# A change to a kernel

A Trainium2 kernel in raw Bass. Each change is traced through the code before it is run; then its result is given, and at the end why.

## The inputs

From the reference program:

~~~python
kernel_name = 'mk_seq_preln_d1_jaxref_r4_d279df'
_drawn_inputs = setup_inputs
def setup_inputs(seed: int=0):
    np.random.seed(seed)
    _w = jnp.asarray
    def _L0_attn_setup():
        import jax, jax.numpy as jnp
        import numpy as np
        N_HEADS = 16
        def _rope_tables(C, d_head):
            i = jnp.arange(d_head // 2, dtype=jnp.float32)
            theta = jnp.power(10000.0, -2.0 * (i - 1.0) / d_head)
            ang = jnp.arange(C, dtype=jnp.float32)[:, None] * theta[None, :]
            return (jnp.cos(ang), jnp.sin(ang))
        def _rotate(t, cos, sin):
            te, to = (t[..., 0::2], t[..., 1::2])
            re = te * cos - to * sin
            ro = te * sin + to * cos
            return jnp.stack([re, ro], axis=-1).reshape(t.shape)
        key = jax.random.key(seed)
        k1, k2, k3 = jax.random.split(key, 3)
        B, C, D = (2, 512, 256)
        x = jax.random.normal(k1, (B, C, D), dtype=jnp.float32)
        Wqkv = jax.random.normal(k2, (D, 3 * D), dtype=jnp.float32) * 0.02
        Wout = jax.random.normal(k3, (D, D), dtype=jnp.float32) * 0.02
        bout = jnp.zeros((D,), dtype=jnp.float32)
        return {'x': x, 'Wqkv': Wqkv, 'Wout': Wout, 'bout': bout}
    _L0_attn_in = _L0_attn_setup()
    def _L0_ffn_setup():
        import jax, jax.numpy as jnp
        import numpy as np
        D_MODEL = 256
        EXPERT_DIM = 128
        N_EXPERTS = 8
        TOP_K = 2
        def _sq_relu(h):
            return jnp.square(jax.nn.relu(h))
        key = jax.random.key(seed)
        ks = jax.random.split(key, 6)
        s = 0.02
        x = jax.random.normal(ks[0], (2, 512, D_MODEL), dtype=jnp.float32)
        Ws1 = jax.random.normal(ks[1], (D_MODEL, EXPERT_DIM), dtype=jnp.float32) * s
        Ws2 = jax.random.normal(ks[2], (EXPERT_DIM, D_MODEL), dtype=jnp.float32) * s
        W1 = jax.random.normal(ks[3], (N_EXPERTS, D_MODEL, EXPERT_DIM), dtype=jnp.float32) * s
        W2 = jax.random.normal(ks[4], (N_EXPERTS, EXPERT_DIM, D_MODEL), dtype=jnp.float32) * s
        Wr = jax.random.normal(ks[5], (D_MODEL, N_EXPERTS), dtype=jnp.float32) * s
        return {'x': x, 'Ws1': Ws1, 'Ws2': Ws2, 'W1': W1, 'W2': W2, 'Wr': Wr}
    _L0_ffn_in = _L0_ffn_setup()
    _d = {'L0_attn_x': _L0_attn_in['x'], 'L0_attn_Wqkv': _L0_attn_in['Wqkv'], 'L0_attn_Wout': _L0_attn_in['Wout'], 'L0_attn_bout': _L0_attn_in['bout'], 'L0_ffn_Ws1': _L0_ffn_in['Ws1'], 'L0_ffn_Ws2': _L0_ffn_in['Ws2'], 'L0_ffn_W1': _L0_ffn_in['W1'], 'L0_ffn_W2': _L0_ffn_in['W2'], 'L0_ffn_Wr': _L0_ffn_in['Wr']}
    _x0 = _d['L0_attn_x']
    _d['L0_attn_x'] = jax.random.normal(jax.random.fold_in(jax.random.key(seed), 1), (8, 1024, 256), dtype=_x0.dtype)
    del _x0
    return _d
def setup_inputs(seed=0):
    import zlib
    import numpy as np
    out = dict(_drawn_inputs(seed))
    spreads = {'L0_attn_bout': (0.0, 0.1)}
    factors = {}
    for name, (base, spread) in spreads.items():
        noise = np.random.default_rng([zlib.crc32(name.encode()), seed]).standard_normal(out[name].shape)
        drawn = base * np.exp(spread * noise) if base else spread * noise
        out[name] = jnp.asarray(drawn.astype(out[name].dtype))
    for name, factor in factors.items():
        out[name] = (out[name] * factor).astype(out[name].dtype)
    return out
~~~

## The kernel

This version passes the check below. Parts that the changes do not touch are left out, as marked.

~~~python
import concourse.bass as bass
from concourse import mybir
from contextlib import ExitStack
import numpy as np
F32 = mybir.dt.float32
BF16 = mybir.dt.bfloat16
I32 = mybir.dt.int32
ALU = mybir.AluOpType
ACT = mybir.ActivationFunctionType
AXIS_X = mybir.AxisListType.X
B, C, D = 8, 1024, 256
H, DH = 16, 16
HG = 4
G = H // HG
P = 128
NB = C // P
KC = D // P
E, F = 8, 128
HALF = C // 2
PARTS, TERMS = 3, 6
# ... lines 21 to 23 left out
RING = 3
CHUNKS = [
# ... lines 26 to 44 left out
PV_AT = {8: (0, 0), 10: (0, 1), 18: (1, 0), 20: (1, 1), 30: (2, 0), 31: (2, 1), 32: (2, 2),
         40: (3, 1), 42: (3, 0), 43: (3, 2), 47: (4, 0), 49: (4, 1)}
PV_LAST = {10, 20, 32, 43, 49}
# ... lines 48 to 73 stand in the diff
    return not (last and (kind == "xt" or kind == "qk" and g == G - 1))
def block(nc, x, w_qkv, w_out, b_out, ws1, ws2, w1, w2, wr, cos_in, sin_in, out):
    x_v = x.rearrange("b (n p) d -> b p n d", p=P)
    out_v = out.rearrange("b (n p) d -> b p n d", p=P)
    scratch = nc.dram_tensor("qk_parts", (2, PARTS, 2, DH * HG, C), BF16, kind="Internal").ap()
    with ExitStack() as ctx:
        def sb(name, shape, dt=F32):
            return ctx.enter_context(nc.sbuf_tensor(name, shape, dt))
        def ps(name, shape):
            return ctx.enter_context(nc.psum_tensor(name, shape, F32))
        def sem(name):
            return ctx.enter_context(nc.semaphore(name))
# ... lines 86 to 92 stand in the diff
        x_mid = sb("x_mid", [P, NB, D])
        y_sb = sb("y_sb", [P, 2, C])
        w_qk = sb("w_qk", [P, KC, G, P])
        swap = sb("swap", [P, P], BF16)
        w_v = sb("w_v", [P, KC, D])
        w_o = sb("w_o", [P, 2, D])
        ws1_sb = sb("ws1_sb", [P, KC, F])
        ws2_sb = sb("ws2_sb", [P, D])
        wr_sb = sb("wr_sb", [P, KC, E])
        cos_sb = sb("cos_sb", [P, C])
        sin_sb = sb("sin_sb", [P, C])
# ... lines 104 to 106 left out
        parts = sb("parts", [P, 2, PARTS, HALF], BF16)
        rest = sb("rest", [P, HALF])
        rot = sb("rot", [P, HALF])
        den = sb("den", [P, 2, NB, HG])
        rden = sb("rden", [P, NB, 2, HG])
        spread = [rest[:, :], rot[:, :]]
        stats = sb("stats", [P, NB, 6])
        mean_var = sb("mean_var", [P, 2, NB, 2])
        rstd = sb("rstd", [P, 2, NB])
# ... lines 116 to 122 stand in the diff
        gap = sb("gap", [P, NB])
        gap_exp = sb("gap_exp", [P, NB])
        weight = sb("weight", [P, NB])
        prob = sb("prob", [P, NB, E])
        routed = sb("routed", [1, 1])
        routed_i = sb("routed_i", [1, 1], I32)
# ... lines 129 to 138 stand in the diff
        stage_free = sem("stage_free")
        x_loaded = sem("x_loaded")
        plain_sent = sem("plain_sent")
        rot_sent = sem("rot_sent")
        stacked = [sem("stacked0"), sem("stacked1")]
        out_sent = sem("out_sent")
        scores_ready = sem("scores_ready")
        exp_done = sem("exp_done")
        masked = sem("masked")
        chunk_used = sem("chunk_used")
        y_ready = sem("y_ready")
        y_taken = sem("y_taken")
        spread_ready = sem("spread_ready")
        den_used = sem("den_used")
        full = {k: sem(f"{k}_full") for k in TILES}
        taken = {k: sem(f"{k}_taken") for k in TILES}
        xn_ready = sem("xn_ready")
        xn2_ready = sem("xn2_ready")
        middle_ready = sem("middle_ready")
        low_ready = sem("low_ready")
        x_acc_used = sem("x_acc_used")
        x_copied = sem("x_copied")
        gap_ready = sem("gap_ready")
        gap_exped = sem("gap_exped")
        weight_ready = sem("weight_ready")
        hidden_ready = sem("hidden_ready")
# ... lines 165 to 171 stand in the diff
        def at1(b, per, k):
# ... lines 173 to 178 stand in the diff
        @program.sync
        def _(sp):
            sp.dma_start(stage, w_qkv.rearrange("(k p) n -> p k n", p=P)[:, :, 0:2 * D]).then_inc(loaded, 16)
            sp.dma_start(x_in[:, :, :], x_v[0]).then_inc(x_loaded, 16)
            sp.dma_start(w_v[:, :, :], w_qkv.rearrange("(k p) n -> p k n", p=P)[:, :, 2 * D:3 * D]).then_inc(loaded, 16)
            sp.dma_start(cos_sb[:, :], cos_in).then_inc(loaded, 16)
            sp.dma_start(sin_sb[:, :], sin_in).then_inc(loaded, 16)
            wo_v = w_out.rearrange("(p a j d) n -> a j d p n", p=2, a=2, j=HG)
            for a in range(2):
                for j in range(HG):
                    sp.dma_start(w_o[32 * j + DH * a:32 * j + DH * (a + 1), :, :], wo_v[a, j]).then_inc(loaded, 16)
            sp.dma_start(bias[:, :], b_out.rearrange("(a n) -> a n", a=1).to_broadcast([P, D])).then_inc(loaded, 16)
            sp.dma_start(ws1_sb[:, :, :], ws1.rearrange("(k p) f -> p k f", p=P)).then_inc(loaded, 16)
            sp.dma_start(ws2_sb[:, :], ws2).then_inc(loaded, 16)
            sp.dma_start(wr_sb[:, :, :], wr.rearrange("(k p) e -> p k e", p=P)).then_inc(loaded, 16)
            def send_parts(b, g, outs=None):
                parity = g % 2
                if not (isinstance(b, int) and b == 0 and g == 0):
                    sp.wait_ge(stacked[1 - parity], at(b, 2 * 12 * 16, (g + parity) // 2 * 12 * 16))
                    sp.sem_inc(held["sp"], 1)
                for half in range(2):
                    for kind, sent in ((0, plain_sent), (1, rot_sent)):
                        sp.wait_ge(low_ready, at(b, 16, 4 * g + 2 * half + kind + 1))
                        sp.sem_inc(held["sp"], 1)
                        sp.dma_start(scratch[kind, :, :, :, half * HALF:(half + 1) * HALF].rearrange("c s r t -> (s r) c t"),
                                     parts[:, kind, :, :]).then_inc(sent, 16)
                    if outs is not None:
                        send_out(outs, half)
                if not (isinstance(b, int) and b == 0 and g < 2):
                    sp.wait_ge(scores_ready, at(b, G * NSTEP, (g - 1) * NSTEP))
                    sp.sem_inc(held["sp"], 1)
                for kind, sent in ((0, plain_sent), (1, rot_sent)):
                    sp.wait_ge(sent, at(b, 8 * 16, 2 * 16 * (g + 1)))
                    sp.sem_inc(held["sp"], 1)
                    src = scratch[kind].rearrange("c s (d h) t -> c s d (h t)", h=HG)
                    for side_no, runs in ((0, [(0, 1), (0, 1), (0, 1), (1, 1), (1, 1), (2, 1)]),
                                          (1, [(0, 3), (0, 2), (0, 1)])):
                        row = 0
                        if side_no == 0:
                            for part, copies in ((0, 3), (1, 2), (2, 1)):
# ... lines 219 to 221 left out
                                sp.dma_start(stack[row:row + copies * DH, parity, kind, 0, :], s).then_inc(stacked[parity], 16)
                                row += copies * DH
                        else:
                            for first, n in runs:
                                sp.dma_start(stack[row:row + n * DH, parity, kind, 1, :],
                                             src[0:n, 1]).then_inc(stacked[parity], 16)
                                row += n * DH
            def batch(b, first, last):
                for g in range(G):
# ... lines 231 to 234 left out
                    if g == 1 and not last:
                        sp.wait_ge(x_copied, at(b, 1, 1))
                        sp.sem_inc(held["sp"], 1)
                        sp.dma_start(x_in[:, :, :], x_v[b + 1]).then_inc(x_loaded, 16)
                if not first:
# ... lines 240 to 248 stand in the diff
            with sp.Fori(1, B - 1) as b:
                batch(b, False, False)
            batch(B - 1, False, True)
            for g in range(G):
                send_out(B - 1, g)
            sp.wait_ge(out_sent, at1(B, 16 * G, 0))
        @program.gpsimd
        def _(pool):
            nc.gpsimd.memset(ones[:, :], 1.0).then_inc(consts, 1)
            nc.gpsimd.memset(ident[:, :], 0.0).then_inc(consts, 1)
            nc.gpsimd.memset(swap[:, :], 0.0).then_inc(consts, 1)
# ... lines 260 to 268 left out
            def mask(b, g, c):
                for j in range(HG):
                    step = LAST_STEP[c] - (HG - 1 - j if c < 4 else 1 - j // 2)
                    pool.wait_ge(exp_done, at(b, G * NSTEP, g * NSTEP + step + 1))
# ... lines 273 to 328 left out
        def _(act):
# ... lines 330 to 335 left out
            def act_step(b, first, g, s, step):
                n = g * NSTEP + s
                act.wait_ge(scores_ready, at(b, G * NSTEP, n + 1))
                src = score_tile(n)
# ... lines 340 to 365 left out
        def _(pe):
            pe.wait_ge(loaded, 16 * LOADS)
            pe.wait_ge(consts, 7)
            def scores_step(b, first, g, s, step):
# ... lines 370 to 372 left out
                elif not first:
                    user = max(m for m in range(G * NSTEP) if m % RING == n)
                    pe.wait_ge(exp_done, at(b - 1, G * NSTEP, user + 1))
# ... lines 376 to 378 left out
                if step[0] == "den":
                    _, j, i = step
                    for half in range(2):
                        mm = nc.tensor.matmul(tile[:, half * HALF:(half + 1) * HALF], q[:, j, i * P:(i + 1) * P],
                                              k[:, j, half * HALF:(half + 1) * HALF], start=True, stop=True)
                else:
                    _, c, j = step
                    for h in ((j,) if c < 4 else (j, j + 1)):
                        for bank, col, i, q0, n in CHUNKS[c]:
                            col += (bank + h - j) * HALF
                            mm = nc.tensor.matmul(tile[:, col:col + n], k[:, h, i * P:(i + 1) * P], q[:, h, q0:q0 + n],
                                                  start=True, stop=True)
                mm.then_inc(scores_ready, 1)
            def heads_step(b, first, g, s):
                c, piece = PV_AT[s]
                bank, col, i, q0, n = CHUNKS[c][piece]
                col += bank * HALF
                if s in Y_FIRST and not (first and g == 0 and Y_FIRST[s] == 0):
                    pe.wait_ge(y_taken, at(b, 2 * G, 2 * g + Y_FIRST[s]))
                if g == 0:
                    pe.wait_ge(taken["v"], at(b, 4, i // 2 + 1))
                if c in MASKS:
                    done = sum(m for k, m in MASKS.items() if k <= c)
                    pe.wait_ge(masked, at(b, G * MASKS_UNIT, g * MASKS_UNIT + done))
                else:
                    pe.wait_ge(exp_done, at(b, G * NSTEP, g * NSTEP + LAST_STEP[c] + 1))
                o0 = q0 % HALF
                for j in range(HG):
                    h = g * HG + j
                    mm = nc.tensor.matmul(y_ps[32 * j:32 * j + 32, o0:o0 + n], v_sb[:, i, h, :, :],
                                          probs[:, (5 * g + c) % 2, j, col:col + n], start=s in Y_FIRST, stop=s in Y_LAST,
                                          tile_position=(0, 32 * j), skip_group_check=True)
                if s in PV_LAST:
                    mm.then_inc(chunk_used, 1)
                elif s in Y_LAST:
                    mm.then_inc(y_ready, 1)
            def v_tile(b, t, i):
                for k in range(KC):
                    mm = nc.tensor.matmul(side[:, i * D:(i + 1) * D], xnt[:, k, (2 * t + i) * P:(2 * t + i + 1) * P],
# ... lines 418 to 470 stand in the diff
                else:
# ... lines 472 to 487 stand in the diff
                pe.wait_ge(routed_ready, at(b, 1, 1))
                pe.sem_inc(held["pe"], 1)
                count = pe.value_load(routed_i[0:1, 0:1], min_val=0, max_val=C)
                with pe.If(count > 0):
                    with pe.Fori(0, E) as e:
                        base = at1(b, TILES["gen"], 0) + e * 12
                        pe.wait_ge(expert_loaded, at(b, 32 * E, 32) + e * 32)
                        pe.sem_inc(held["pe"], 1)
                        for pair in range(4):
                            pe.wait_ge(gate_ready, at(b, 4 * E, pair + 1) + e * 4)
                            pe.wait_ge(taken["gen"], base + 3 * pair)
                            for i in range(2):
                                mm = nc.tensor.transpose(side[:, i * P:(i + 1) * P], gate[:, i * P:(i + 1) * P], ident[:, :])
                            mm.then_inc(full["gen"], 1)
                            pe.wait_ge(taken["gen"], base + (3 * pair + 1))
                            for k in range(KC):
                                mm = nc.tensor.matmul(side[:, 0:2 * P], w1_now[:, k, :], xn2t[:, k, 2 * pair * P:2 * (pair + 1) * P],
                                                      start=k == 0, stop=k == KC - 1)
                            mm.then_inc(full["gen"], 1)
                            pe.wait_ge(taken["gen"], base + (3 * pair + 2))
                            for i in range(2):
                                mm = nc.tensor.matmul(side[:, i * D:(i + 1) * D], hidden[:, i * P:(i + 1) * P], w2_now[:, :],
                                                      start=True, stop=True)
                            mm.then_inc(full["gen"], 1)
                with pe.Else():
                    pe.sem_inc(full["gen"], TILES["gen"])
            def tile_of(b, g, kind, t):
                if kind == "qk":
                    return (b, 4 * (g + 1) + t) if g < G - 1 else (b + 1, t)
                if kind in ("norm", "acc"):
                    pair = PAIR_OF[g]
                    return b - pair, TILES[kind] // 2 * pair + t
                return (b if kind == "v" else b + 1 if kind == "xt" else b - 1), t
            def side_step(b, first, last, g, s, before):
# ... lines 522 to 528 left out
                if not second:
                    for k0, b0, n0 in before:
                        pe.wait_ge(taken[k0], (at1 if k0 in ("ffn", "gen") else at)(b0, TILES[k0], n0 + 1))
# ... lines 532 to 548 left out
            def batch(b, first, last):
                before = [("qk", b, 3)] + ([] if first else [("ffn", b - 2, TILES["ffn"] - 1)])
                for g in range(G):
                    parity = g % 2
                    pe.wait_ge(stacked[parity], at(b, 2 * 12 * 16, (g // 2 + 1) * 12 * 16))
                    for s, step in enumerate(STEPS):
# ... lines 555 to 558 left out
                        if (g, s) == BRANCH and not first:
                            for k0, b0, n0 in before:
                                pe.wait_ge(taken[k0], at(b0, TILES[k0], n0 + 1))
                            experts(b - 1)
# ... lines 563 to 608 stand in the diff
                dve.drain()
            def inverse_root(n, var, result):
                v, a, y = (r[:, 0:n] for r in root)
                nc.vector.tensor_scalar(v, var, EPS, None, ALU.add)
                settle()
                nc.vector.tensor_scalar(a.bitcast(I32), v.bitcast(I32), 1, None, ALU.logical_shift_right)
                settle()
                nc.vector.tensor_scalar(y.bitcast(I32), a.bitcast(I32), -1.0, float(0x5f3759df), ALU.mult, ALU.add)
                settle()
                for i in range(3):
                    nc.vector.scalar_tensor_tensor(a, y, -0.5, y, ALU.mult, ALU.mult)
                    settle()
                    nc.vector.tensor_tensor(a, a, v, ALU.mult)
# ... lines 622 to 630 stand in the diff
                settle()
                inverse_root(NB, mean_var[:, which, :, 1], rstd[:, which, :])
# ... lines 633 to 639 stand in the diff
                if t == 0 and not first:
# ... lines 641 to 658 stand in the diff
                if low_before is not None:
                    dve.wait_ge(low_ready, low_before)
                nc.vector.tensor_tensor(rest[:, :], src, parts[:, kind, 0, :], ALU.subtract)
# ... lines 662 to 680 stand in the diff
                    split(1, rot[:, :], None)
                    middle(1)
            def reciprocals(b, g):
                dve.wait_ge(exp_done, at(b, G * NSTEP, (g + 1) * NSTEP))
# ... lines 685 to 695 left out
            def take_y(b, g, t):
                if t == 0:
                    dve.wait_ge(y_ready, at(b, G, g + 1))
                else:
                    dve.wait_ge(chunk_used, at(b, 5 * G, 5 * (g + 1)))
                y = y_sb[:, g // 2, (1 - t) * HALF:(2 - t) * HALF]
                if g % 2 == 0:
                    nc.vector.tensor_copy(y, y_ps[:, :]).then_inc(y_taken, 1)
# ... lines 704 to 730 stand in the diff
                elif t in (1, 3):
                    blocks = slice(t // 2 * NB // 2, (t // 2 + 1) * NB // 2)
                    nc.vector.tensor_copy(logits[:, blocks, :], side[:, 0:NB // 2 * E].rearrange("p (i e) -> p i e", e=E)
                                          ).then_inc(taken["route"], 1)
                else:
                    nc.vector.tensor_reduce(routed[:, :], side[0:1, 0:NB], AXIS_X, ALU.add).then_inc(taken["route"], 1)
                    settle()
                    nc.vector.tensor_copy(routed_i[:, :], routed[:, :]).then_inc(routed_ready, 1)
                if t == 3:
                    settle()
                    for i in range(NB):
                        nc.vector.max(top[:, i, :], logits[:, i, :])
                    settle()
                    nc.vector.tensor_tensor(gap[:, :], top[:, :, 1], top[:, :, 0], ALU.subtract).then_inc(gap_ready, 1)
            def route(b):
                dve.wait_ge(gap_exped, at(b, 1, 1))
                nc.vector.tensor_scalar(weight[:, :], gap_exp[:, :], 1.0, None, ALU.add)
                settle()
# ... lines 749 to 766 stand in the diff
                count = dve.value_load(routed_i[0:1, 0:1], min_val=0, max_val=C)
                with dve.If(count > 0):
                    for i in range(NB):
                        nc.vector.tensor_scalar(prob[:, i, :], logits[:, i, :], top[:, i, 0:1], weight[:, i:i + 1],
                                                ALU.is_equal, ALU.mult)
                    settle()
                    with dve.Fori(0, E) as e:
                        base = at(b, TILES["gen"], 0) + e * 12
                        for pair in range(4):
                            for i in range(2):
                                last = nc.vector.tensor_copy(gate[:, i * P:(i + 1) * P],
                                                             prob[:, 2 * pair + i, bass.ds(e, 1)].to_broadcast([P, P]))
                            last.then_inc(gate_ready, 1)
                            settle()
                            dve.wait_ge(full["gen"], base + (3 * pair + 1))
# ... lines 782 to 794 stand in the diff
                    dve.sem_inc(taken["gen"], TILES["gen"])
                    dve.sem_inc(gate_ready, 4 * E)
                settle()
            def batch(b, first, last):
                for g in range(G):
                    b0, g0 = (b, g - 1) if g else (b - 1, G - 1)
                    for s in range(NSTEP):
# ... lines 802 to 804 left out
                        if kind == "norm" and t == 0:
                            if g == 2:
                                reciprocals(b0, g0)
                            spread_reciprocals(at(b, 16, 12 if g == 1 else 16))
# ... lines 809 to 821 stand in the diff
                            v_tile(b, first, t)
                        elif kind == "xt":
                            xt_tile(b + 1, t)
                        elif kind == "qk":
                            b1, g1 = (b, g + 1) if g < G - 1 else (b + 1, 0)
# ... lines 827 to 842 left out
            dve.sem_inc(taken["ffn"], 1)
            dve.sem_inc(taken["gen"], 1)
            dve.wait_ge(loaded, 16 * LOADS)
            for k in range(KC):
                for g in range(G):
                    for a in range(2):
                        src = stage[:, k, a * D + g * HG * DH:a * D + (g + 1) * HG * DH].rearrange("p (h d) -> p d h", d=DH)
                        dst = w_qk[:, k, g, a * HG * DH:(a + 1) * HG * DH].rearrange("p (d h) -> p d h", h=HG)
                        last = nc.vector.tensor_copy(dst, src)
            last.then_inc(weights_ready, 1)
            dve.wait_ge(weights_ready, 1)
# ... lines 854 to 865 stand in the diff
            batch(B - 1, False, True)
            last_b = B - 1
# ... lines 868 to 887 stand in the diff
    i = np.arange(DH // 2, dtype=np.float32)
    theta = np.power(np.float32(10000.0), np.float32(-2.0) * (i - np.float32(1.0)) / np.float32(DH))
    angle = np.arange(C, dtype=np.float32)[None, :] * theta[:, None]
    d = (np.arange(P) % (DH * HG)) // HG
# ... lines 892 to 912 left out
~~~

## The check

Each version is built for the chip and then run in the instruction-level simulator with its race detector on. The run must end, and the outputs must be finite and agree with the reference within bounds. A version can fail by a data race, a semaphore race, a deadlock, NaN or inf, wrong values, a read of memory that it has not written, or a refusal by the build. The simulator fills memory that was never written with NaN and refuses most reads of bytes that still belong to an earlier tile.

## Change 1, to the kernel above

~~~diff
--- before.py
+++ after.py
@@ -48,26 +48,27 @@
 Y_FIRST, Y_LAST = {8: 0, 42: 1}, {40, 49}
 TAKE_Y = 41
 SIDE = [
-    {0: ("v", 0), 2: ("v", 1), 4: ("v", 2), 6: ("v", 3),
-     12: ("qk", 0), 19: ("qk", 1), 22: ("qk", 2), 28: ("qk", 3)},
-    {0: ("qk", 0), 7: ("qk", 1), 11: ("qk", 2), 17: ("qk", 3), 22: ("norm", 0), 24: ("norm", 1),
+    {0: ("v", 0), 4: ("v", 1), 8: ("v", 2), 12: ("v", 3),
+     16: ("qk", 0), 22: ("qk", 1), 26: ("qk", 2), 34: ("qk", 3)},
+    {0: ("qk", 0), 7: ("qk", 1), 11: ("qk", 2), 18: ("qk", 3), 22: ("norm", 0), 24: ("norm", 1),
      26: ("acc", 0), 28: ("acc", 1), 34: ("acc", 2), 36: ("acc", 3)},
-    {0: ("qk", 0), 4: ("t2", 0), 7: ("qk", 1), 9: ("t2", 1), 11: ("qk", 2), 15: ("t2", 2), 17: ("qk", 3),
-     19: ("t2", 3), 21: ("route", 0), 23: ("route", 1), 25: ("route", 2), 27: ("route", 3),
-     29: ("norm", 0), 33: ("norm", 1), 35: ("route", 4), 36: ("acc", 0), 38: ("acc", 1), 41: ("acc", 2),
+    {0: ("qk", 0), 5: ("t2", 0), 7: ("qk", 1), 9: ("t2", 1), 11: ("qk", 2), 15: ("t2", 2), 17: ("qk", 3),
+     19: ("t2", 3), 21: ("route", 0), 24: ("route", 1), 26: ("route", 2), 28: ("route", 3),
+     31: ("norm", 0), 33: ("norm", 1), 35: ("acc", 0), 37: ("acc", 1), 39: ("route", 4), 41: ("acc", 2),
      44: ("acc", 3)},
-    {0: ("xt", 0), 2: ("xt", 1), 4: ("xt", 2), 6: ("xt", 3), 11: ("qk", 0), 14: ("ffn", 0), 16: ("ffn", 1),
-     19: ("qk", 1), 21: ("qk", 2), 24: ("ffn", 2), 27: ("qk", 3), 29: ("ffn", 3), 33: ("ffn", 4),
-     35: ("ffn", 5), 37: ("ffn", 6), 39: ("ffn", 7)},
+    {0: ("xt", 0), 3: ("xt", 1), 6: ("xt", 2), 9: ("xt", 3), 11: ("qk", 0), 16: ("ffn", 0), 18: ("qk", 1),
+     21: ("ffn", 1), 23: ("qk", 2), 27: ("ffn", 2), 29: ("qk", 3), 32: ("ffn", 3), 35: ("ffn", 4),
+     37: ("ffn", 5), 39: ("ffn", 6), 44: ("ffn", 7)},
 ]
 IN_TWO = {("v", 0), ("v", 1), ("v", 2), ("v", 3), ("qk", 0), ("qk", 2)}
+FFN = [("up", 0), ("up", 1), ("down", 0), ("up", 2), ("down", 1), ("up", 3), ("down", 2), ("down", 3)]
 PAIR_OF = {1: 1, 2: 0}
 TILES = {"v": 4, "xt": 4, "qk": 4 * G, "norm": 4, "acc": 8, "t2": 4, "route": 5, "ffn": 8, "gen": 12 * E}
 STATS2 = (1, 44)
-STATS1 = (2, 33)
+STATS1 = {(2, 2): 0, (2, 6): 1, (2, 10): 2, (2, 14): 3, (2, 46): 4}
 COPY = (1, 44)
-GAP = (2, 28)
-BRANCH = (2, 46)
+GAP = (2, 36)
+BRANCH = (3, 12)
 def runs(kind, g, first, last):
     if first and (kind in ("t2", "route", "ffn") or kind in ("norm", "acc") and PAIR_OF[g] == 1):
         return False
@@ -86,7 +87,7 @@
         stack = sb("stack", [P, 2, 2, 2, HG * C], BF16)
         probs = sb("probs", [P, 2, HG, C])
         x_in = sb("x_in", [P, NB, D])
-        xn = sb("xn", [P, 2, D])
+        xn = sb("xn", [P, 2, 2, D])
         xnt = sb("xnt", [P, KC, C])
         v_sb = sb("v_sb", [P, NB, H, 2, DH])
         x_acc = sb("x_acc", [P, NB, D])
@@ -116,7 +117,7 @@
         root = [sb(f"root{i}", [P, NB]) for i in range(3)]
         xn2t = sb("xn2t", [P, KC, C])
         hidden = sb("hidden", [P, 2 * P])
-        hidden2 = sb("hidden2", [P, 2 * P])
+        hidden2 = sb("hidden2", [P, 2, 2 * P])
         logits_t = sb("logits_t", [E, HALF])
         logits = sb("logits", [P, NB, E])
         top = sb("top", [P, NB, 8])
@@ -129,10 +130,9 @@
         gate = sb("gate", [P, 2 * P])
         w1_now = sb("w1_now", [P, KC, F])
         w2_now = sb("w2_now", [P, D])
-        y_out = sb("y_out", [P, 2, D])
         scores = ps("scores", [P, RING, 2 * HALF])
         y_ps = ps("y_ps", [P, HALF])
-        side = ps("side", [P, HALF])
+        side = ps("side", [P, HALF])[:, :]
         loaded = sem("loaded")
         consts = sem("consts")
         weights_ready = sem("weights_ready")
@@ -165,7 +165,7 @@
         routed_ready = sem("routed_ready")
         expert_loaded = sem("expert_loaded")
         gate_ready = sem("gate_ready")
-        y_out_ready = sem("y_out_ready")
+        out_ready = sem("out_ready")
         program = ctx.enter_context(nc.Block())
         LOADS = 16
         held = {e: sem(f"held_{e}") for e in ("sp", "pool", "pe", "dve")}
@@ -173,6 +173,9 @@
             return b * per + k + 1
         def score_tile(n):
             return scores[:, n % RING, :]
+        def bank(n):
+            n %= 2 * RING
+            return scores[:, n // 2, n % 2 * HALF:(n % 2 + 1) * HALF]
         def at(b, per, k):
             return b * per + k
         stage = probs[:, 0, 0, 0:KC * 2 * D].rearrange("p (k n) -> p k n", k=KC)
@@ -240,9 +243,9 @@
                     for pair in range(0 if last else 2, G):
                         send_out(b - 1, pair)
             def send_out(b, g):
-                sp.wait_ge(y_out_ready, at(b, G, g + 1))
+                sp.wait_ge(out_ready, at(b, G, g + 1))
                 sp.sem_inc(held["sp"], 1)
-                sp.dma_start(out_v[b][:, 2 * g:2 * g + 2, :], y_out[:, :, :]).then_inc(out_sent, 16)
+                sp.dma_start(out_v[b][:, 2 * g:2 * g + 2, :], x_mid[:, 2 * g:2 * g + 2, :]).then_inc(out_sent, 16)
             sp.sem_inc(out_sent, 1)
             send_parts(0, 0)
             batch(0, True, False)
@@ -418,53 +421,54 @@
                                           w_v[:, k, :], start=k == 0, stop=k == KC - 1)
                 if i == 1:
                     mm.then_inc(full["v"], 1)
-            def xt_tile(b, t):
+            def xt_tile(b, t, side=side):
                 pe.wait_ge(xn_ready, at(b, 4, t + 1))
                 for k in range(KC):
                     for i in range(2):
-                        mm = nc.tensor.transpose(side[:, (2 * k + i) * P:(2 * k + i + 1) * P], xn[:, i, k * P:(k + 1) * P],
+                        mm = nc.tensor.transpose(side[:, (2 * k + i) * P:(2 * k + i + 1) * P], xn[:, t % 2, i, k * P:(k + 1) * P],
                                                  ident[:, :])
                 mm.then_inc(full["xt"], 1)
-            def qk_tile(b, g, t, k):
+            def qk_tile(b, g, t, k, side=side):
                 half = t // 2
                 if t % 2 == 0:
                     if t == 0 and k == 0 and g == 0:
                         pe.wait_ge(taken["xt"], at(b, 4, 4))
-                    mm = nc.tensor.matmul(side[:, :], w_qk[:, k, g, :], xnt[:, k, half * HALF:(half + 1) * HALF],
+                    mm = nc.tensor.matmul(side, w_qk[:, k, g, :], xnt[:, k, half * HALF:(half + 1) * HALF],
                                           start=k == 0, stop=k == KC - 1)
                     if k == 0:
                         return
                 else:
                     pe.wait_ge(low_ready, at(b, 16, 4 * g + t))
                     for i in range(PARTS):
-                        mm = nc.tensor.matmul(side[:, :], swap[:, :], parts[:, 0, i, :], start=i == 0, stop=i == PARTS - 1)
+                        mm = nc.tensor.matmul(side, swap[:, :], parts[:, 0, i, :], start=i == 0, stop=i == PARTS - 1)
                 mm.then_inc(full["qk"], 1)
-            def norm_tile(b, pair, t):
+            def norm_tile(b, pair, t, side=side):
                 pe.wait_ge(spread_ready, at(b, 4, 2 * pair + t + 1))
                 for i in range(NB // 2):
                     mm = nc.tensor.transpose(side[:, i * P:(i + 1) * P], spread[t][:, i * P:(i + 1) * P], ident[:, :])
                 mm.then_inc(full["norm"], 1)
-            def acc_tile(b, pair, t):
+            def acc_tile(b, pair, t, side=side):
                 if t == 0:
                     pe.wait_ge(taken["norm"], at(b, 4, 2 * pair + 2))
                 for i in range(2):
                     mm = nc.tensor.matmul(side[:, i * D:(i + 1) * D], y_sb[:, pair, (2 * t + i) * P:(2 * t + i + 1) * P],
                                           w_o[:, pair, :], start=True, stop=True)
                 mm.then_inc(full["acc"], 1)
-            def t2_tile(b, t):
+            def t2_tile(b, t, side=side):
                 pe.wait_ge(xn2_ready, at(b, 4, t + 1))
                 for k in range(KC):
                     for i in range(2):
-                        mm = nc.tensor.transpose(side[:, (2 * k + i) * P:(2 * k + i + 1) * P], xn[:, i, k * P:(k + 1) * P],
+                        mm = nc.tensor.transpose(side[:, (2 * k + i) * P:(2 * k + i + 1) * P], xn[:, t % 2, i, k * P:(k + 1) * P],
                                                  ident[:, :])
                 mm.then_inc(full["t2"], 1)
-            def route_tile(b, t):
+            def route_tile(b, t, side=side):
                 if t < 4 and t % 2 == 0:
                     cols = slice(t // 2 * HALF, (t // 2 + 1) * HALF)
                     pe.wait_ge(taken["t2"], at(b, 4, t + 2))
                     for k in range(KC):
                         mm = nc.tensor.matmul(side[0:E, :], wr_sb[:, k, :], xn2t[:, k, cols], start=k == 0, stop=k == KC - 1)
                 elif t < 4:
+                    pe.wait_ge(taken["route"], at(b, TILES["route"], t))
                     pe.sem_inc(held["pe"], 1)
                     for i in range(NB // 2):
                         mm = nc.tensor.transpose(side[:, i * E:(i + 1) * E], logits_t[:, i * P:(i + 1) * P], ident[0:E, 0:E])
@@ -472,16 +476,16 @@
                     pe.wait_ge(weight_ready, at(b, 1, 1))
                     mm = nc.tensor.matmul(side[:, 0:NB], ones[:, :], weight[:, :], start=True, stop=True)
                 mm.then_inc(full["route"], 1)
-            def ffn_tile(b, t):
-                pair = t // 2
-                if t % 2 == 0:
+            def ffn_tile(b, t, side=side):
+                what, pair = FFN[t]
+                if what == "up":
                     for k in range(KC):
                         mm = nc.tensor.matmul(side[:, 0:2 * P], ws1_sb[:, k, :], xn2t[:, k, 2 * pair * P:2 * (pair + 1) * P],
                                               start=k == 0, stop=k == KC - 1)
                 else:
                     pe.wait_ge(hidden_ready, at(b, 4, pair + 1))
                     for i in range(2):
-                        mm = nc.tensor.matmul(side[:, i * D:(i + 1) * D], hidden2[:, i * P:(i + 1) * P], ws2_sb[:, :],
+                        mm = nc.tensor.matmul(side[:, i * D:(i + 1) * D], hidden2[:, pair % 2, i * P:(i + 1) * P], ws2_sb[:, :],
                                               start=True, stop=True)
                 mm.then_inc(full["ffn"], 1)
             def experts(b):
@@ -563,46 +567,31 @@
                             before = before + [("gen", b - 1, TILES["gen"] - 1)]
             pe.wait_ge(weights_ready, 1)
             for t in range(4):
-                if t:
-                    pe.wait_ge(taken["xt"], t)
-                xt_tile(0, t)
-            pe.wait_ge(taken["xt"], 4)
+                xt_tile(0, t, bank(t))
             for t in range(4):
-                if t:
-                    pe.wait_ge(taken["qk"], t)
                 for k in range(KC if t % 2 == 0 else 1):
-                    qk_tile(0, 0, t, k)
+                    qk_tile(0, 0, t, k, bank(4 + t))
             batch(0, True, False)
             with pe.Fori(1, B - 1) as b:
                 batch(b, False, False)
             batch(B - 1, False, True)
             last = B - 1
+            for t in range(2):
+                norm_tile(last, 1, t, bank(t))
+            for t in range(4):
+                acc_tile(last, 1, t, bank(2 + t))
+            for t in range(4):
+                t2_tile(last, t, bank(t))
+            pe.wait_ge(taken["acc"], at(last, 8, 8))
+            for t in range(TILES["route"]):
+                route_tile(last, t, bank(4 + t))
             pe.wait_ge(taken["ffn"], at1(last - 1, TILES["ffn"], TILES["ffn"]))
-            for t in range(2):
-                if t:
-                    pe.wait_ge(taken["norm"], at(last, 4, 3))
-                norm_tile(last, 1, t)
-            for t in range(4):
-                if t:
-                    pe.wait_ge(taken["acc"], at(last, 8, 4 + t))
-                acc_tile(last, 1, t)
-            pe.wait_ge(taken["acc"], at(last, 8, 8))
-            for t in range(4):
-                if t:
-                    pe.wait_ge(taken["t2"], at(last, 4, t))
-                t2_tile(last, t)
-            pe.wait_ge(taken["t2"], at(last, 4, 4))
-            for t in range(TILES["route"]):
-                if t:
-                    pe.wait_ge(taken["route"], at(last, TILES["route"], t))
-                route_tile(last, t)
-            pe.wait_ge(taken["route"], at(last, TILES["route"], TILES["route"]))
             experts(last)
             pe.wait_ge(taken["gen"], at1(last, TILES["gen"], TILES["gen"]))
             for t in range(TILES["ffn"]):
-                if t:
-                    pe.wait_ge(taken["ffn"], at1(last, TILES["ffn"], t))
-                ffn_tile(last, t)
+                if t >= 4:
+                    pe.wait_ge(taken["ffn"], at1(last, TILES["ffn"], t - 3))
+                ffn_tile(last, t, bank(t % 4))
         @program.vector
         def _(dve):
             def settle():
@@ -622,9 +611,10 @@
                     settle()
                     nc.vector.scalar_tensor_tensor(result if i == 2 else y, a, 1.5, y, ALU.add, ALU.mult)
                     settle()
-            def layernorm_stats(src, which):
-                for i in range(NB):
+            def block_stats(src, t):
+                for i in (2 * t, 2 * t + 1):
                     nc.vector.bn_stats(stats[:, i, :], src[:, i, :])
+            def layernorm_stats(which):
                 settle()
                 for i in range(NB):
                     nc.vector.bn_aggr(mean_var[:, which, i, :], stats[:, i, :])
@@ -633,7 +623,7 @@
             def layernorm(src, which, t, ready):
                 for i in range(2):
                     blk = 2 * t + i
-                    last = nc.vector.tensor_scalar(xn[:, i, :], src[:, blk, :], mean_var[:, which, blk, 0:1],
+                    last = nc.vector.tensor_scalar(xn[:, t % 2, i, :], src[:, blk, :], mean_var[:, which, blk, 0:1],
                                                    rstd[:, which, blk:blk + 1], ALU.subtract, ALU.mult)
                 last.then_inc(ready, 1)
             def v_tile(b, first, t):
@@ -641,18 +631,18 @@
                     dve.wait_ge(chunk_used, at(b, 5 * G, 0))
                 dve.wait_ge(full["v"], at(b, 4, t + 1))
                 for a in range(2):
-                    src = side[:, :].rearrange("p (i q a c) -> p i q a c", i=2, a=2, c=HG * DH)[:, :, :, a, :]
+                    src = side.rearrange("p (i q a c) -> p i q a c", i=2, a=2, c=HG * DH)[:, :, :, a, :]
                     for i in range(2):
                         last = nc.vector.tensor_copy(
                             v_sb[:, 2 * t + i, :, a, :].rearrange("p (q a h) d -> p q a h d", a=2, h=HG)[:, :, a],
                             src[:, i].rearrange("p q (h d) -> p q h d", d=DH))
                 last.then_inc(taken["v"], 1)
-            def xt_tile(b, t):
+            def xt_tile(b, t, side=side):
                 dve.wait_ge(full["xt"], at(b, 4, t + 1))
-                nc.vector.tensor_copy(xnt[:, :, 2 * t * P:(2 * t + 2) * P], side[:, :].rearrange("p (k n) -> p k n", k=KC)
+                nc.vector.tensor_copy(xnt[:, :, 2 * t * P:(2 * t + 2) * P], side.rearrange("p (k n) -> p k n", k=KC)
                                       ).then_inc(taken["xt"], 1)
-                if t < 3:
-                    layernorm(x_in, 0, t + 1, xn_ready)
+                if t < 2:
+                    layernorm(x_in, 0, t + 2, xn_ready)
             def split(kind, src, low_before):
                 nc.vector.tensor_copy(parts[:, kind, 0, :], src)
                 settle()
@@ -662,19 +652,19 @@
             def middle(kind):
                 settle()
                 nc.vector.tensor_copy(parts[:, kind, 1, :], rest[:, :]).then_inc(middle_ready, 1)
-            def qk_tile(b, g, t, very_first):
+            def qk_tile(b, g, t, very_first, side=side):
                 half = t // 2
                 cols = slice(half * HALF, (half + 1) * HALF)
                 dve.wait_ge(full["qk"], at(b, 16, 4 * g + t + 1))
                 if not (very_first and half == 0):
                     dve.wait_ge((plain_sent, rot_sent)[t % 2], at(b, 8 * 16, 16 * (2 * g + half)))
                 if t % 2 == 0:
-                    split(0, side[:, :], None if very_first and t == 0 else at(b, 16, 4 * g + t))
-                    nc.vector.tensor_tensor(rot[:, :], side[:, :], cos_sb[:, cols], ALU.mult).then_inc(taken["qk"], 1)
+                    split(0, side, None if very_first and t == 0 else at(b, 16, 4 * g + t))
+                    nc.vector.tensor_tensor(rot[:, :], side, cos_sb[:, cols], ALU.mult).then_inc(taken["qk"], 1)
                     middle(0)
                 else:
                     dve.wait_ge(low_ready, at(b, 16, 4 * g + t))
-                    nc.vector.tensor_tensor(rest[:, :], side[:, :], sin_sb[:, cols], ALU.mult).then_inc(taken["qk"], 1)
+                    nc.vector.tensor_tensor(rest[:, :], side, sin_sb[:, cols], ALU.mult).then_inc(taken["qk"], 1)
                     settle()
                     nc.vector.tensor_tensor(rot[:, :], rot[:, :], rest[:, :], ALU.add)
                     settle()
@@ -704,27 +694,33 @@
                 else:
                     nc.vector.tensor_tensor(y, y_ps[:, :], y, ALU.add).then_inc(y_taken, 1)
                 settle()
-            def norm_tile(b, pair, t):
+            def norm_tile(b, pair, t, side=side):
                 dve.wait_ge(full["norm"], at(b, 4, 2 * pair + t + 1))
                 y = y_sb[:, pair, (1 - t) * HALF:(2 - t) * HALF]
-                nc.vector.tensor_tensor(y, side[:, :], y, ALU.mult).then_inc(taken["norm"], 1)
-            def acc_tile(b, pair, t):
+                nc.vector.tensor_tensor(y, side, y, ALU.mult).then_inc(taken["norm"], 1)
+            def acc_tile(b, pair, t, side=side):
                 if pair == 0 and t == 0:
                     dve.wait_ge(x_copied, at(b, 1, 1))
+                if pair == 1 and t == 0:
+                    dve.wait_ge(out_sent, at1(b, 16 * G, 0))
                 blocks = slice(2 * t, 2 * t + 2)
                 dve.wait_ge(full["acc"], at(b, 8, 4 * pair + t + 1))
-                src = side[:, :].rearrange("p (i d) -> p i d", i=2)
+                src = side.rearrange("p (i d) -> p i d", i=2)
                 into = x_mid if pair else x_acc
                 nc.vector.tensor_tensor(into[:, blocks, :], src, x_acc[:, blocks, :], ALU.add).then_inc(taken["acc"], 1)
-                if pair and t == 3:
-                    dve.drain().then_inc(x_acc_used, 1)
-            def t2_tile(b, t):
+                if pair:
+                    if t == 3:
+                        dve.drain().then_inc(x_acc_used, 1)
+                    else:
+                        settle()
+                    block_stats(x_mid, t)
+            def t2_tile(b, t, side=side):
                 dve.wait_ge(full["t2"], at(b, 4, t + 1))
-                nc.vector.tensor_copy(xn2t[:, :, 2 * t * P:(2 * t + 2) * P], side[:, :].rearrange("p (k n) -> p k n", k=KC)
+                nc.vector.tensor_copy(xn2t[:, :, 2 * t * P:(2 * t + 2) * P], side.rearrange("p (k n) -> p k n", k=KC)
                                       ).then_inc(taken["t2"], 1)
-                if t < 3:
-                    layernorm(x_mid, 1, t + 1, xn2_ready)
-            def route_tile(b, t):
+                if t < 2:
+                    layernorm(x_mid, 1, t + 2, xn2_ready)
+            def route_tile(b, t, side=side):
                 dve.wait_ge(full["route"], at(b, TILES["route"], t + 1))
                 if t in (0, 2):
                     nc.vector.tensor_copy(logits_t[:, :], side[0:E, :]).then_inc(taken["route"], 1)
@@ -749,18 +745,19 @@
                 nc.vector.reciprocal(weight[:, :], weight[:, :])
                 settle()
                 nc.vector.tensor_scalar(weight[:, :], weight[:, :], 1.0, None, ALU.is_ge).then_inc(weight_ready, 1)
-            def ffn_tile(b, t):
-                pair = t // 2
+            def ffn_tile(b, t, side=side):
+                what, pair = FFN[t]
                 dve.wait_ge(full["ffn"], at(b, TILES["ffn"], t + 1))
-                if t % 2 == 0:
-                    nc.vector.tensor_scalar(hidden[:, :], side[:, 0:2 * P], 0.0, None, ALU.max).then_inc(taken["ffn"], 1)
+                if what == "up":
+                    h = hidden2[:, pair % 2, :]
+                    nc.vector.tensor_scalar(h, side[:, 0:2 * P], 0.0, None, ALU.max).then_inc(taken["ffn"], 1)
                     settle()
-                    nc.vector.tensor_tensor(hidden2[:, :], hidden[:, :], hidden[:, :], ALU.mult).then_inc(hidden_ready, 1)
-                else:
-                    dve.wait_ge(out_sent, at1(b, 16 * G, 16 * pair))
-                    nc.vector.tensor_tensor(y_out[:, :, :], side[:, :].rearrange("p (i d) -> p i d", i=2),
-                                            x_mid[:, 2 * pair:2 * pair + 2, :], ALU.add).then_inc(taken["ffn"], 1)
-                    dve.drain().then_inc(y_out_ready, 1)
+                    nc.vector.tensor_tensor(h, h, h, ALU.mult).then_inc(hidden_ready, 1)
+                else:
+                    y = x_mid[:, 2 * pair:2 * pair + 2, :]
+                    nc.vector.tensor_tensor(y, side.rearrange("p (i d) -> p i d", i=2), y, ALU.add
+                                            ).then_inc(taken["ffn"], 1)
+                    dve.drain().then_inc(out_ready, 1)
             def experts(b):
                 dve.wait_ge(routed_ready, at(b, 1, 1))
                 dve.sem_inc(held["dve"], 1)
@@ -782,13 +779,13 @@
                             nc.vector.tensor_copy(gate[:, :], side[:, 0:2 * P]).then_inc(taken["gen"], 1)
                             settle()
                             dve.wait_ge(full["gen"], base + (3 * pair + 2))
-                            nc.vector.scalar_tensor_tensor(hidden2[:, :], side[:, 0:2 * P], 0.0, gate[:, :], ALU.max, ALU.mult)
+                            nc.vector.scalar_tensor_tensor(hidden2[:, 0, :], side[:, 0:2 * P], 0.0, gate[:, :], ALU.max, ALU.mult)
                             settle()
-                            nc.vector.tensor_tensor(hidden[:, :], hidden2[:, :], hidden2[:, :], ALU.mult
+                            nc.vector.tensor_tensor(hidden[:, :], hidden2[:, 0, :], hidden2[:, 0, :], ALU.mult
                                                     ).then_inc(taken["gen"], 1)
                             dve.wait_ge(full["gen"], base + (3 * pair + 3))
                             x = x_mid[:, 2 * pair:2 * pair + 2, :]
-                            nc.vector.tensor_tensor(x, side[:, :].rearrange("p (i d) -> p i d", i=2), x, ALU.add
+                            nc.vector.tensor_tensor(x, side.rearrange("p (i d) -> p i d", i=2), x, ALU.add
                                                     ).then_inc(taken["gen"], 1)
                             settle()
                 with dve.Else():
@@ -809,13 +806,19 @@
                         if s == 25 and g != 2 and not (first and g == 0):
                             reciprocals(b0, g0)
                         if (g, s) == STATS2 and not first:
-                            layernorm_stats(x_mid, 1)
-                            layernorm(x_mid, 1, 0, xn2_ready)
-                        if (g, s) == STATS1 and not last:
-                            dve.wait_ge(x_loaded, at(b, 16, 32))
-                            layernorm_stats(x_in, 0)
-                        if g == 3 and s == 0 and not last:
-                            layernorm(x_in, 0, 0, xn_ready)
+                            layernorm_stats(1)
+                            for t0 in range(2):
+                                layernorm(x_mid, 1, t0, xn2_ready)
+                        if (g, s) in STATS1 and not last:
+                            t0 = STATS1[g, s]
+                            if t0 == 0:
+                                dve.wait_ge(x_loaded, at(b, 16, 32))
+                            if t0 < 4:
+                                block_stats(x_in, t0)
+                            else:
+                                layernorm_stats(0)
+                                for t0 in range(2):
+                                    layernorm(x_in, 0, t0, xn_ready)
                         if s == TAKE_Y:
                             take_y(b, g, 0)
                         if kind == "v":
@@ -854,12 +857,15 @@
             nc.vector.memset(gap[:, :], 0.0).then_inc(stage_free, 1)
             dve.wait_ge(consts, 7)
             dve.wait_ge(x_loaded, 16)
-            layernorm_stats(x_in, 0)
-            layernorm(x_in, 0, 0, xn_ready)
             for t in range(4):
-                xt_tile(0, t)
+                block_stats(x_in, t)
+            layernorm_stats(0)
+            for t in range(2):
+                layernorm(x_in, 0, t, xn_ready)
             for t in range(4):
-                qk_tile(0, 0, t, True)
+                xt_tile(0, t, bank(t))
+            for t in range(4):
+                qk_tile(0, 0, t, True, bank(4 + t))
             batch(0, True, False)
             with dve.Fori(1, B - 1) as b:
                 batch(b, False, False)
@@ -868,20 +874,21 @@
             reciprocals(last_b, G - 1)
             spread_reciprocals(at(last_b, 16, 16))
             for t in range(2):
-                norm_tile(last_b, 1, t)
+                norm_tile(last_b, 1, t, bank(t))
             for t in range(4):
-                acc_tile(last_b, 1, t)
-            layernorm_stats(x_mid, 1)
-            layernorm(x_mid, 1, 0, xn2_ready)
+                acc_tile(last_b, 1, t, bank(2 + t))
+            layernorm_stats(1)
+            for t in range(2):
+                layernorm(x_mid, 1, t, xn2_ready)
             for t in range(4):
-                t2_tile(last_b, t)
+                t2_tile(last_b, t, bank(t))
             for t in range(TILES["route"]):
                 if t == 4:
                     route(last_b)
-                route_tile(last_b, t)
+                route_tile(last_b, t, bank(4 + t))
             experts(last_b)
             for t in range(TILES["ffn"]):
-                ffn_tile(last_b, t)
+                ffn_tile(last_b, t, bank(t % 4))
 _INS = ['L0_attn_x', 'L0_attn_Wqkv', 'L0_attn_Wout', 'L0_attn_bout', 'L0_ffn_Ws1', 'L0_ffn_Ws2', 'L0_ffn_W1',
         'L0_ffn_W2', 'L0_ffn_Wr']
 def rope_tables():
~~~

### Trace

1. Hunks in order.
   - SIDE, STATS1, GAP and BRANCH are rescheduled, and FFN is new.
   - `xn` grows to [P,2,2,D] and `hidden2` to [P,2,2P]. `y_out` goes, and `side` becomes an AP.
   - `y_out_ready` becomes `out_ready`. `bank(n)` maps onto the six `scores` banks. `send_out` reads `x_mid`.
   - PE tiles take a `side` argument. `route_tile` gains a wait. `ffn_tile` follows FFN.
   - The PE prologue and tail use `bank`, with waits removed.
   - DVE: `block_stats` is split out, layernorm runs two tiles ahead, `acc_tile` waits on `out_sent`, the down tile adds into `x_mid`, and the prologue and tail mirror PE.

2. Space, bytes per partition.
   - stack 65536, probs 32768, v_sb 16384; x_in, xnt, x_acc, x_mid, y_sb, xn2t 49152; w_qk, cos, sin, xn 16384: 180224.
   - parts 6144; w_v, w_o, rest, rot, hidden2, logits_t 12288; ws1, ws2, hidden, gate, w1_now, w2_now 6144: 204800.
   - The small printed tensors come to about 2184: 206984. Lines 104 to 106 hide some (bias, ones, ident at least, likely 2048).
   - The usable space is about 208 KiB. Growth is 2048 + 1024 - 2048 = 1024. About 4 KiB remains on that estimate. PSUM stays at 6 + 1 + 1 = 8 banks.

3. Prologue banks. xt tiles use banks 0..3; qk tiles use `bank(4 + t)` = 4, 5, 0, 1.
   - Is bank 0 reused before DVE has read xt 0? `pe.wait_ge(taken["xt"], at(b, 4, 4))` stands before qk 0, so all four are read.
   - Batch 0's first three score tiles carry no exp wait and write banks 0..5. Before them PE waits `stacked[0] >= 192`. SP sends those stacks only after `plain_sent` and `rot_sent`, hence after `low_ready` 4, which follows the DVE reads of every qk bank. Ordered.

4. `xn` slots. DVE writes tiles 0 and 1, then `xt_tile(t)` waits `full["xt"] >= 4b+t+1` before `layernorm(x_in, 0, t + 2, ...)` fills slot t%2.
   - Trip t=0 refills slot 0 after PE transposed tile 0; t=1 refills slot 1; t=2 and 3 write nothing. `xn_ready` gains four per batch, matching `at(b, 4, t + 1)`.
   - t2 is alike. Do the two norms meet in `xn`? STATS2 fills at (1,44) and t2 drains it at (2,5..19). STATS1 index 4 fills at (2,46) and xt drains it at (3,0..9). DVE has waited every `full` in between.

5. `stats` is shared. `block_stats(x_mid, t)` runs at (1,26), 28, 34, 36 and is aggregated at (1,44). x_in is measured at (2,2..14) and aggregated at (2,46). No overlap.
   - Is x_mid visible to `bn_stats`? t<3 calls `settle()`, a drain; t=3 has `dve.drain().then_inc(x_acc_used, 1)` first. The Trainium skill warns that a DVE read-after-write is not safe by program order, and the drain or explicit wait covers it.
   - The wait now at (2,2) is `x_loaded >= 16b + 32`, the load of batch b+1. SP issues it after `x_copied`, whose engine acts at COPY (1,44), fed by `x_acc_used` from (1,36). `send_parts(b, 2)` needs qk tiles from g=1, scores of g=0 and SP's own DMAs (`stacked`, `plain_sent`, `rot_sent`). Nothing printed there needs DVE past (2,2), so no cycle.

6. Output from `x_mid`. The down tile writes `x_mid[pair]`, drains, increments `out_ready`; SP then sends. Next writer: `acc_tile(b,1,0)`, with `dve.wait_ge(out_sent, at1(b, 16 * G, 0))` = 64b+1.
   - b=0: 1, met by the initial `sem_inc`. b=1: 65, all four sends of batch 0. b=7: 449, all of batches 0..6, those of batch 6 sent by `range(0 if last else 2, G)`.
   - Could batch b's own sends supply the count? Those need ffn tiles of b, later on DVE. The full total is required, so concurrent DMAs cannot satisfy it partially.
   - Experts also write `x_mid`, but BRANCH (3,12) precedes the first ffn tile at (3,16).

7. `hidden2`. Order: up0, up1, down0, up2, down1, up3, down2, down3. up2 rewrites slot 0 after DVE waited down0's `full["ffn"]`; up3 rewrites slot 1 after down1. `hidden_ready` goes 1, 2, 3, 4 in pair order, as the down tiles expect.
   - `h = h*h` in place has identical operands and a settle before it.

8. SP and ffn interleave in g=3. `send_parts` sends half 0 after qk1 (18), then `send_out(outs, half)`, if `outs` is passed, waits down0 (27).
   - Does qk2 (23) need something behind that wait? It needs `plain_sent` of half 0, issued earlier. qk3 (29) needs `rot_sent` of half 0, also earlier. Pair 1 needs down1 (35), not blocked by SP. No cycle.

9. Side chain and two-step tiles. v occupies 0-1, 4-5, 8-9, 12-13; qk0 and qk2 in g=0 take 16-17 and 26-27. No collision.
   - In g=3 qk0 takes 11-12, and BRANCH is 12. The side step at 12 sits in lines 555 to 558, left out; the code after it reads `before`, which fits a side step placed first. BRANCH's plain `at` is right for qk or acc entries; ffn is not the preceding tile. In the last batch `before` ends at acc 3.
   - Heads at s=8, 10 need v of chunk 0. CHUNKS is left out. The eight pieces between `Y_FIRST` 8 and `Y_LAST` 40 form one output half, so early low blocks are plausible, not proven.

10. Route and GAP. route 3 at 28, GAP 36, route 4 at 39. ACT's exp at 36 needs scores already issued by PE at 36; PE at 39 then waits `weight_ready`. No cycle. The added `taken["route"] >= 5b+t` at t=1, 3 names the copy of `logits_t`; correct.

11. Tail.
   - norm in banks 0, 1: `spread_ready` follows `reciprocals`, which waits all `exp_done`, so ACT has left `scores`.
   - acc in banks 2..5 follows `taken["norm"]`. t2 in 0..3 waits `xn2_ready`, issued after every acc read.
   - route in 4, 5, 0, 1, 2: acc count 8 frees 4, 5; route 2 waits t2 count 4, freeing 0, 1, 2.
   - experts uses `side`, last held by ffn of last-1, awaited. It also waits `routed_ready`, which follows the route 4 read.
   - ffn in banks 0..3: t=4 waits `at1(last, 8, 1)`, that is, tile 0 read; t=7 waits tile 3. The removed waits are all replaced.

12. Names and operands. `bank` is also a local in `heads_step` and `scores_step`, where it shadows harmlessly; the prologue's call resolves to the outer function. `side.rearrange` on an AP is as used on other APs. Each DVE instruction reads at most one PSUM tensor.

13. Pool and ACT order. `low_ready` producers are among lines left out. qk3 in g=0 moved from 28 to 34; if their order against masks is a fixed list it could matter, but nothing printed shows that.

14. Weighing. No fault follows from the printed lines. The riskiest new access is the DMA read of `x_mid` against the next batch's accumulation, closed by `dve.wait_ge(out_sent, at1(b, 16 * G, 0))`. What remains is a hang through unprinted schedule positions. The forecast is a pass.

Verdict before the run: it passes the check (chance of passing: 77 in 100).

### Result

The version passed the check.

## Why change 1 passed

A near version failed with a data race:

~~~text
RaceCondition: Single-core race (core 0)
WRITE(logits_t) without proper synchronization with prior op READ(logits_t) which is PE instruction #6292, but this WRITE is only synchronized with PE instructions through #6285.
Prior Instruction I-6978 :  PE Matmult out=[dt.float32@scores_set+512:[[3072, 128], [1, 8]]] in=[dt.float32@ident_set:[[128, 8], [1, 8]], dt.float32@logits_t_set:[[512, 8], [1, 128]]] start_tensor_calc=True stop_tensor_calc=True is_transpose=True tile_size=(32, 128) tile_position=(0, 0) 
[cut]
~~~

From that version to this one:

~~~diff
--- before.py
+++ after.py
@@ -469,4 +469,5 @@
                         mm = nc.tensor.matmul(side[0:E, :], wr_sb[:, k, :], xn2t[:, k, cols], start=k == 0, stop=k == KC - 1)
                 elif t < 4:
+                    pe.wait_ge(taken["route"], at(b, TILES["route"], t))
                     pe.sem_inc(held["pe"], 1)
                     for i in range(NB // 2):
~~~

The tail was the easiest place to break. The change removes its `pe.wait_ge(taken["route"], at(last, TILES["route"], t))` and gives every route tile its own bank through `bank(4 + t)`. Separate banks free the PSUM output, but `logits_t` remains a single SBUF buffer: DVE writes it at t=0 and 2, and PE transposes it at t=1 and 3.

The added `pe.wait_ge(taken["route"], at(b, TILES["route"], t))` keeps it right. At t=1 it needs 5b+1, which the t=0 copy of `logits_t` supplies, and at t=3 it needs 5b+3, which the t=2 copy supplies. In the other direction, that copy waits `full["route"]` at 5b+3, later in PE order than the t=1 transposes.

The near version lacks only that line. Its message names a PE transpose reading `logits_t` into `scores_set+512`. That is bank 1, or `bank(4 + 3)`: route tile 3. The unsynchronised write is cut from the message; the tail has two `logits_t` writes, the copies at t=0 and t=2. DVE's wait covers PE only through #6285, while the read is #6292. The t=2 copy waits for tile 2's last matmul, directly ahead of tile 3, so a gap of seven does not fit it. If only matmuls and transposes are numbered, four transposes of tile 1, two matmuls of tile 2 and the first transpose of tile 3 make seven, which points to the t=0 copy: its wait covers only tile 0. Either way the missing line is what lets PE reach the transposes before the copy.

In the kernel before, the removed tail wait gave this order. The deciding rule comes from code and message: a cross-engine read needs a wait that covers its producer, directly or through another engine's wait.

On a chip. No chip run of this version is shown, and a pass in the simulator leaves that open.

The trace in hindsight. The forecast was right. Step 10 decided it: the added `taken["route"]` wait "names the copy of `logits_t`", the pair in the near version's message. Step 14 ranked the `x_mid` DMA read as riskier.

Step 11 is false in "The removed waits are all replaced": the per-tile norm and acc waits have no successor; distinct banks make them unnecessary. The byte sums and semaphore counts recompute as written.

Step 2's total, step 5's COPY order, step 9's two-step tiles and low blocks, step 10's exp timing and step 13 rested on left-out lines. The pass settles the space doubt and shows no hang in that run.

To carry over. When a change gives tiles separate PSUM banks and drops the waits that serialised them, check every SBUF buffer those tiles still share for a wait on its latest writer.
